# A change to a kernel

A Trainium2 kernel in Tile for eight cores. Each change is traced through the code before it is run; then its result is given, and at the end why.

## The inputs

From the reference program:

~~~python
kernel_name = 'mk_adj_ffn_d1_adj_r2_12a894'
_drawn_inputs = setup_float32
def setup_float32(seed: int=0):
    np.random.seed(seed)
    _w = jnp.asarray
    def _rec_inputs():
        import jax
        import jax.numpy as jnp
        _gk = jax.random.key(0)
        x = -0.0005207 + 1.001 * jax.random.normal(jax.random.fold_in(_gk, 1), (4096, 128), jnp.float32)
        _a = jax.random.bernoulli(jax.random.fold_in(_gk, 2), 0.00195312, (4096, 4096))
        _af = _a.astype(jnp.float32)
        adj = _af
        return (x, adj)
    x, adj = _rec_inputs()
    def _L0_gnn_setup():
        import jax, jax.numpy as jnp
        import numpy as np
        N, M, D = (4096, 4096, 128)
        GAMMA = 0.1
        NEG = -9000000000000000.0
        XAVIER_GAIN = 1.414
        key = jax.random.key(0)
        k1, k2, k3, k4, k5 = jax.random.split(key, 5)
        input1 = jax.random.normal(k1, (N, D), dtype=jnp.float32)
        input2 = jax.random.normal(k2, (M, D), dtype=jnp.float32)
        adj = (jax.random.uniform(k3, (N, M)) < 0.004).astype(jnp.float32)
        std = XAVIER_GAIN * float(np.sqrt(2.0 / (D + 1)))
        a1 = jax.random.normal(k4, (D, 1), dtype=jnp.float32) * std
        a2 = jax.random.normal(k5, (D, 1), dtype=jnp.float32) * std
        return {'input1': input1, 'input2': input2, 'adj': adj, 'a1': a1, 'a2': a2}
    _L0_gnn_all = _L0_gnn_setup()
    _L0_gnn_in = {k: v for k, v in _L0_gnn_all.items() if k in ('input2', 'a1', 'a2')}
    del _L0_gnn_all
    def _L0_ffn_setup():
        import jax, jax.numpy as jnp
        import numpy as np
        IN_CH = 128
        OUT_CH = 128
        key = jax.random.key(0)
        kx, kw, kb = jax.random.split(key, 3)
        x = jax.random.normal(kx, (8, 2048, IN_CH), dtype=jnp.float32)
        bound = 1.0 / np.sqrt(IN_CH)
        weight = jax.random.uniform(kw, (OUT_CH, IN_CH), dtype=jnp.float32, minval=-bound, maxval=bound)
        bias = jax.random.uniform(kb, (OUT_CH,), dtype=jnp.float32, minval=-bound, maxval=bound)
        return {'x': x, 'weight': weight, 'bias': bias}
    _L0_ffn_all = _L0_ffn_setup()
    _L0_ffn_in = {k: v for k, v in _L0_ffn_all.items() if k in ('weight', 'bias')}
    del _L0_ffn_all
    return {'x': x, 'adj': adj, 'L0_gnn_input2': _L0_gnn_in['input2'], 'L0_gnn_a1': _L0_gnn_in['a1'], 'L0_gnn_a2': _L0_gnn_in['a2'], 'L0_ffn_weight': _L0_ffn_in['weight'], 'L0_ffn_bias': _L0_ffn_in['bias']}
def setup_float32(seed=0):
    import zlib
    import numpy as np
    out = dict(_drawn_inputs(seed))
    spreads = {}
    factors = {'L0_ffn_bias': 3.466}
    for name, (base, spread) in spreads.items():
        noise = np.random.default_rng([zlib.crc32(name.encode()), seed]).standard_normal(out[name].shape)
        drawn = base * np.exp(spread * noise) if base else spread * noise
        out[name] = jnp.asarray(drawn.astype(out[name].dtype))
    for name, factor in factors.items():
        out[name] = (out[name] * factor).astype(out[name].dtype)
    return out
def setup_inputs():
    return {k: jnp.asarray(v).astype(jnp.bfloat16) for k, v in setup_float32(0).items()}
~~~

## The kernel

This version passes the check below.

~~~python
import math
import concourse.bass as bass
import concourse.tile as tile
from concourse import mybir
from concourse.masks import make_identity
BF = mybir.dt.bfloat16
F32 = mybir.dt.float32
I32 = mybir.dt.int32
ALU = mybir.AluOpType
ACT = mybir.ActivationFunctionType
AX = mybir.AxisListType
ET = mybir.EngineType
PSUM = bass.MemoryType.PSUM
N_IT = 4
N_JT = 32
LOG_SCALE = 72.0 * math.log(2.0)
LN_EPS = 1e-5
T_LIMIT = 20.0
RHO_LIMIT = 2.0 ** 25
NEG_BIG = -3.0e38
DEN_TINY = 2.0 ** -110
SETS = (range(0, 7), range(7, 12), range(12, 17), range(17, 22), range(22, 27), range(27, 32))
D1, P, A, D2, D3, D4 = SETS
CUT = 12
def input_shard_spec():
    return {
        "x": (("core_a", "core_b", "hbm"), None),
        "adj": (("core_a", "core_b", "hbm"), None),
    }
def kernel(tc, ins, outs):
    nc = tc.nc
    x, adj, vin = ins["x"], ins["adj"], ins["L0_gnn_input2"]
    a1, a2, wf, bias = ins["L0_gnn_a1"], ins["L0_gnn_a2"], ins["L0_ffn_weight"], ins["L0_ffn_bias"]
    out = outs[0]
    with (
        tc.tile_pool(name="const", bufs=1) as cp,
        tc.tile_pool(name="big", bufs=1) as bp,
        tc.tile_pool(name="work", bufs=2) as wp,
        tc.tile_pool(name="dram", bufs=1, space=bass.MemoryType.DRAM) as dp,
        tc.tile_pool(name="tp", bufs=2, space=PSUM) as tpp,
        tc.tile_pool(name="acc", bufs=1, space=PSUM) as accp,
        tc.tile_pool(name="misc", bufs=1, space=PSUM) as mp,
        tc.manual_schedule(engines={ET.PE, ET.DVE, ET.Activation, ET.SP, ET.Pool}),
    ):
        nc.scalar.preload_act_table_set("natural_log_exp_and_others")
        xs = cp.tile([128, N_IT, 128], BF, name="xs")
        nc.sync.dma_start(out=xs[:], in_=x[:, :].rearrange("(t p) d -> p t d", p=128))
        a1s = cp.tile([128, 1], BF, name="a1s")
        a2s = cp.tile([128, 1], BF, name="a2s")
        nc.scalar.dma_start(out=a1s[:], in_=a1[:, :])
        nc.scalar.dma_start(out=a2s[:], in_=a2[:, :])
        ws = cp.tile([128, 128], BF, name="ws")
        nc.scalar.dma_start(out=ws[:], in_=wf[:, :])
        bs = cp.tile([1, 128], BF, name="bs")
        nc.scalar.dma_start(out=bs[:], in_=bias[:].rearrange("(a d) -> a d", a=1))
        vT = [bp.tile([128, 1, 2048], BF, name=f"vT{h}") for h in range(2)]
        for h in range(2):
            nc.sync.dma_start_transpose(out=vT[h][:], in_=vin[h * 2048:(h + 1) * 2048, :])
        PIECES = {it: (((0, N_JT),) if it == 2 else ((0, CUT), (CUT, N_JT))) for it in range(N_IT)}
        aTt = {}
        for it in range(N_IT):
            for lo, hi in PIECES[it]:
                aTt[it, lo] = bp.tile([128, hi - lo, 128], BF, name=f"aT{it}_{lo}")
                nc.sync.dma_start_transpose(out=aTt[it, lo][:], in_=adj[it * 128:(it + 1) * 128, lo * 128:hi * 128])
        def aT(it, lo, hi):
            for a, b in PIECES[it]:
                if a <= lo and hi <= b:
                    return aTt[it, a][:, lo - a:hi - a, :]
        warm = cp.tile([128, 128], BF, name="warm")
        nc.vector.memset(warm[:], 1.0)
        ones = cp.tile([128, 512], BF, name="ones")
        nc.vector.memset(ones[:], 1.0)
        nls = cp.tile([128, 1], F32, name="nls")
        nc.vector.memset(nls[:], -LOG_SCALE)
        epsc = cp.tile([128, 1], F32, name="epsc")
        nc.vector.memset(epsc[:], LN_EPS)
        tiny = cp.tile([128, 1], F32, name="tiny")
        nc.vector.memset(tiny[:], 1e-30)
        tinyd = cp.tile([128, 1], F32, name="tinyd")
        nc.vector.memset(tinyd[:], DEN_TINY * 2.0 ** 40)
        ident = cp.tile([128, 128], BF, name="ident")
        make_identity(nc, ident[:])
        identf = cp.tile([128, 128], F32, name="identf")
        make_identity(nc, identf[:])
        va = []
        for g in range(4):
            vg = bp.tile([128, 8, 130], BF, name=f"va{g}")
            nc.gpsimd.memset(vg[:, :, 128:130], 1.0)
            va.append(vg)
        wm = accp.tile([128, 512], F32, name="wm", tag="acc2")
        for _ in range(42):
            nc.tensor.matmul(wm[:, 0:128], lhsT=warm[:], rhs=warm[:], start=True, stop=True)
        ea = cp.tile([128, N_JT], F32, name="ea")
        eb = cp.tile([128, N_JT], F32, name="eb")
        t_all = cp.tile([128, N_JT], F32, name="t_all")
        t2 = cp.tile([128, N_JT], F32, name="t2")
        tps = mp.tile([128, N_JT], F32, name="tps", tag="m")
        tvs, accs = {}, {}
        def v_cols(jt):
            return vT[jt // 16][:, 0, (jt % 16) * 128:(jt % 16) * 128 + 128]
        def v_dot(g):
            for jt in range(g * 8, g * 8 + 8):
                nc.tensor.matmul(tps[:, jt:jt + 1], lhsT=v_cols(jt), rhs=a2s[:],
                                 start=(jt == 0), stop=(jt % 8 == 7), skip_group_check=True)
        def v_back(g):
            tvs[g] = tpp.tile([128, 1024], BF, name="tv", tag="tp")
            for b in range(8):
                nc.tensor.transpose(tvs[g][:, b * 128:(b + 1) * 128], v_cols(g * 8 + b), ident[:])
        def v_aug(g):
            nc.scalar.activation(va[g][:, :, 0:128], tvs[g][:].rearrange("p (b d) -> p b d", b=8), ACT.Copy)
        def v_exp(h):
            hs = slice(h * 16, (h + 1) * 16)
            nc.scalar.activation(ea[:, hs], tps[:, hs], ACT.Exp, bias=nls[:])
            nc.scalar.activation(eb[:, hs], tps[:, hs], ACT.Exp, bias=nls[:], scale=0.2)
        def product(it, jts, lhs, reg, first, last):
            if it not in accs:
                accs[it] = accp.tile([128, 512], F32, name=f"acc{it}", tag=f"acc{it}")
            for jt in jts:
                nc.tensor.matmul(accs[it][:, reg * 256:reg * 256 + 129], lhsT=lhs(jt),
                                 rhs=va[jt // 8][:, jt % 8, 0:129],
                                 start=(first and jt == 0), stop=(last and jt == N_JT - 1), skip_group_check=True)
        LO, HI = range(0, CUT), range(CUT, N_JT)
        def agg(it, jts=range(N_JT)):
            product(it, jts, lambda jt: aT(it, jt, jt + 1)[:, 0, :], 0, True, True)
        a1r = cp.tile([128, 128], BF, name="a1r")
        a1f = cp.tile([128, 1], F32, name="a1f")
        st = cp.tile([128, N_IT, 6], F32, name="st")
        mv = cp.tile([128, N_IT, 2], F32, name="mv")
        rs = cp.tile([128, N_IT], F32, name="rs")
        xn = cp.tile([128, N_IT, 128], BF, name="xn")
        xT = cp.tile([128, 512], BF, name="xT")
        rho = cp.tile([128, 512], BF, name="rho")
        chk = cp.tile([128, 2], F32, name="chk")
        xmb = cp.tile([128, N_IT, 128], F32, name="xmb")
        x0 = cp.tile([128, N_IT, 128], F32, name="x0")
        us = [bp.tile([128, len(r), 512], BF, name=f"u{r[0]}") for r in SETS]
        def u(jt):
            for r, t in zip(SETS, us):
                if jt in r:
                    return t[:, jt - r[0], :]
        def upper(eng, jts):
            for jt in jts:
                eng.tensor_scalar(out=u(jt), in0=rho[:], scalar1=ea[:, jt:jt + 1], scalar2=eb[:, jt:jt + 1],
                                  op0=ALU.mult, op1=ALU.max)
        def upper_act(jts):
            lrs = [wp.tile([128, 512], F32, name="lr", bufs=4) for _ in jts]
            for jt, lr in zip(jts, lrs):
                nc.scalar.activation(lr[:], sp[:], ACT.Relu, bias=t_all[:, jt:jt + 1])
            for jt, lr in zip(jts, lrs):
                nc.scalar.activation(u(jt), lr[:], ACT.Exp, scale=0.8, bias=t2[:, jt:jt + 1])
        for t in range(N_IT):
            nc.vector.bn_stats(out=st[:, t, :], in_=xs[:, t, :])
        for t in range(N_IT):
            nc.vector.bn_aggr(out=mv[:, t, :], in_=st[:, t, :])
        nc.scalar.activation(rs[:], mv[:, :, 1], ACT.Ln, bias=epsc[:])
        nc.scalar.activation(rs[:], rs[:], ACT.Exp, scale=-0.5)
        wst = cp.tile([128, 1], F32, name="wst")
        wc = cp.tile([128, 128], BF, name="wc")
        nc.scalar.activation(wc[:], ws[:], ACT.Copy, scale=1.0 / 128.0, accum_out=wst[:])
        nc.gpsimd.tensor_scalar(out=wc[:], in0=ws[:], scalar1=wst[:], scalar2=None, op0=ALU.subtract)
        nc.vector.tensor_copy(out=a1f[:], in_=a1s[:])
        nc.vector.tensor_scalar(out=a1r[:], in0=ones[:, 0:128], scalar1=a1f[:], scalar2=None, op0=ALU.mult)
        for t in range(N_IT):
            nc.vector.tensor_scalar(out=xn[:, t, :], in0=xs[:, t, :], scalar1=mv[:, t, 0:1], scalar2=rs[:, t:t + 1],
                                    op0=ALU.subtract, op1=ALU.mult)
        def center(its):
            for it in its:
                nc.vector.tensor_scalar(out=x0[:, it, :], in0=xs[:, it, :], scalar1=mv[:, it, 0:1], scalar2=None,
                                        op0=ALU.subtract)
        misc = accp.tile([128, 512], F32, name="misc", tag="acc3")
        bb = cp.tile([128, 128], F32, name="bb")
        wT = cp.tile([128, 128], BF, name="wT")
        nc.tensor.matmul(misc[:, 128:256], lhsT=ones[0:1, 0:128], rhs=bs[:], start=True, stop=True)
        v_back(0)
        tx = tpp.tile([128, 1024], BF, name="tx", tag="tp")
        for t in range(N_IT):
            nc.tensor.transpose(tx[:, t * 128:(t + 1) * 128], xn[:, t, :], ident[:])
        nc.vector.tensor_copy(out=xT[:], in_=tx[:, 0:512])
        v_dot(0)
        v_dot(1)
        sp = mp.tile([128, 512], F32, name="sp", tag="sp")
        nc.tensor.matmul(sp[:], lhsT=a1r[:], rhs=xT[:], start=True, stop=True)
        nc.scalar.activation(bb[:], misc[:, 128:256], ACT.Copy)
        v_aug(0)
        v_exp(0)
        center(range(0, 2))
        for it in range(N_IT):
            nc.vector.tensor_scalar(out=xmb[:, it, :], in0=bb[:], scalar1=mv[:, it, 0:1], scalar2=None, op0=ALU.add)
        nc.scalar.activation(rho[:], sp[:], ACT.Exp, scale=0.8, accum_out=chk[:, 0:1])
        upper(nc.vector, range(0, 2))
        v_dot(2)
        v_dot(3)
        v_back(1)
        v_exp(1)
        nc.scalar.activation(t_all[:], tps[:], ACT.Copy)
        nc.vector.tensor_scalar(out=t2[:], in0=t_all[:], scalar1=0.2, scalar2=-LOG_SCALE, op0=ALU.mult, op1=ALU.add)
        v_aug(1)
        upper(nc.gpsimd, P)
        v_back(2)
        okc = cp.tile([128, 2], BF, name="okc")
        flag = cp.tile([1, 1], I32, name="flag")
        nc.vector.tensor_reduce(out=chk[:, 1:2], in_=t_all[:], axis=AX.X, op=ALU.max, apply_absolute_value=True)
        upper(nc.vector, range(2, 3))
        nc.vector.tensor_scalar(out=okc[:, 0:1], in0=chk[:, 1:2], scalar1=T_LIMIT, scalar2=None, op0=ALU.is_le)
        nc.vector.scalar_tensor_tensor(out=okc[:, 1:2], in0=chk[:, 0:1], scalar=RHO_LIMIT, in1=okc[:, 0:1],
                                       op0=ALU.is_le, op1=ALU.mult)
        nc.tensor.matmul(misc[0:1, 0:1], lhsT=okc[:, 1:2], rhs=ones[:, 0:1], start=True, stop=True)
        upper(nc.vector, range(3, 4))
        nc.vector.tensor_scalar(out=flag[:], in0=misc[0:1, 0:1], scalar1=127.5, scalar2=None, op0=ALU.is_lt)
        upper(nc.vector, D1[4:])
        v_back(3)
        agg(0, LO)
        tw = tpp.tile([128, 1024], BF, name="tw", tag="tp")
        nc.tensor.transpose(tw[:, 0:128], wc[:], ident[:])
        v_aug(2)
        v_aug(3)
        upper_act(A[:2])
        nc.scalar.activation(wT[:], tw[:, 0:128], ACT.Copy)
        upper_act(A[2:])
        unsafe = nc.values_load(flag[0:1, 0:1], engines=[ET.DVE, ET.SP, ET.Activation], min_val=0, max_val=1)
        with tc.If(unsafe > 0):
            t_dram = dp.tile([4096], F32, name="t_dram")
            m_dram = dp.tile([512], F32, name="m_dram")
            with tc.tile_pool(name="slow", bufs=1) as fp:
                nc.sync.dma_start(out=t_dram[:].rearrange("(c p) -> p c", p=128), in_=t_all[:])
                s_bc = fp.tile([128, 512], F32, name="s_bc")
                nc.scalar.activation(s_bc[:], sp[:], ACT.Copy)
                t_bc = fp.tile([128, 1024], F32, name="t_bc")
                rows = fp.tile([128, 1024], BF, name="rows")
                pen = fp.tile([128, 1024], F32, name="pen")
                mt = fp.tile([128, N_IT, 4], F32, name="mt")
                for g in range(4):
                    gs = slice(g * 1024, (g + 1) * 1024)
                    nc.sync.dma_start(out=t_bc[:], in_=t_dram[gs].rearrange("(a n) -> a n", a=1).broadcast_to([128, 1024]))
                    for it in range(N_IT):
                        nc.sync.dma_start(out=rows[:], in_=adj[it * 128:(it + 1) * 128, gs])
                        nc.vector.tensor_scalar(out=pen[:], in0=rows[:], scalar1=0.0, scalar2=NEG_BIG,
                                                op0=ALU.is_le, op1=ALU.mult)
                        nc.vector.tensor_tensor(out=pen[:], in0=pen[:], in1=t_bc[:], op=ALU.add)
                        nc.vector.tensor_reduce(out=mt[:, it, g:g + 1], in_=pen[:], axis=AX.X, op=ALU.max)
                mt2 = fp.tile([128, N_IT], F32, name="mt2")
                nc.vector.tensor_reduce(out=mt2[:], in_=mt[:], axis=AX.X, op=ALU.max)
                nc.sync.dma_start(out=m_dram[:].rearrange("(t p) -> p t", p=128), in_=mt2[:])
                m = fp.tile([128, 512], F32, name="m")
                nc.sync.dma_start(out=m[:], in_=m_dram[:].rearrange("(a n) -> a n", a=1).broadcast_to([128, 512]))
                nc.vector.tensor_tensor(out=m[:], in0=m[:], in1=s_bc[:], op=ALU.add)
                nc.vector.scalar_tensor_tensor(out=m[:], in0=m[:], scalar=0.2, in1=m[:], op0=ALU.mult, op1=ALU.max)
                for jt in range(N_JT):
                    z = fp.tile([128, 512], F32, name="z")
                    nc.vector.tensor_scalar(out=z[:], in0=s_bc[:], scalar1=t_all[:, jt:jt + 1], scalar2=None, op0=ALU.add)
                    nc.vector.scalar_tensor_tensor(out=z[:], in0=z[:], scalar=0.2, in1=z[:], op0=ALU.mult, op1=ALU.max)
                    nc.vector.tensor_tensor(out=z[:], in0=z[:], in1=m[:], op=ALU.subtract)
                    nc.vector.tensor_scalar(out=z[:], in0=z[:], scalar1=0.0, scalar2=-200.0, op0=ALU.min, op1=ALU.max)
                    nc.scalar.activation(z[:], z[:], ACT.Exp, bias=nls[:])
                    nc.vector.tensor_copy(out=u(jt), in_=z[:])
        ys, qs = {}, {}
        def epi_y(it):
            qs[it] = wp.tile([128, 2], F32, name="q", bufs=4)
            ys[it] = wp.tile([128, 128], F32, name="y", bufs=4)
            nc.scalar.activation(ys[it][:], accs[it][:, 0:128], ACT.Copy, scale=0.9)
            last = it == N_IT - 1
            nc.scalar.activation(qs[it][:, 0:1], accs[it][:, 128:129], ACT.Ln, scale=0.1 * (1.0 if last else 2.0 ** 40),
                                 bias=tiny[:])
            if last:
                nc.scalar.activation(qs[it][:, 0:1], qs[it][:, 0:1], ACT.Exp, scale=-1.0)
            nc.gpsimd.tensor_tensor(out=ys[it][:], in0=ys[it][:], in1=x0[:, it, :], op=ALU.add)
        mine = bp.tile([128, N_IT, 128], BF, name="mine")
        every = bp.tile([128, N_IT, 1024], BF, name="every")
        w = [bp.tile([128, N_JT, 128], BF, name=f"w{it}") for it in range(N_IT)]
        def weights(it, lo, hi):
            for r, t in zip(SETS, us):
                if lo in r:
                    nc.vector.tensor_tensor(out=w[it][:, lo:hi, :], in0=aT(it, lo, hi),
                                            in1=t[:, lo - r[0]:hi - r[0], it * 128:(it + 1) * 128], op=ALU.min)
        def att(it, jts):
            product(it, jts, lambda jt: w[it][:, jt, :], 1, False, True)
        N_ALT = 2
        zs, rss, svs, zTs = {}, {}, {}, {}
        incs = []
        def epi_c(it):
            q, den = qs[it], accs[it][:, 384:385]
            if it < N_IT - 1:
                nc.scalar.activation(q[:, 1:2], den, ACT.Ln, bias=tinyd[:], scale=2.0 ** 40)
                nc.scalar.activation(q[:, 1:2], q[:, 1:2], ACT.Exp, scale=-1.0, bias=q[:, 0:1])
            else:
                nc.vector.tensor_scalar(out=q[:, 1:2], in0=den, scalar1=DEN_TINY, scalar2=q[:, 0:1],
                                        op0=ALU.max, op1=ALU.mult)
                nc.vector.reciprocal(out=q[:, 1:2], in_=q[:, 1:2])
        def epi_z(it):
            z = zs[it] = wp.tile([128, 128], F32, name="z", bufs=4)
            if it < N_ALT:
                cn = wp.tile([128, 128], F32, name="cn")
                nc.scalar.activation(cn[:], accs[it][:, 256:384], ACT.Copy, scale=qs[it][:, 1:2])
                nc.gpsimd.tensor_tensor(out=z[:], in0=cn[:], in1=ys[it][:], op=ALU.add)
            else:
                nc.vector.scalar_tensor_tensor(out=z[:], in0=accs[it][:, 256:384], scalar=qs[it][:, 1:2],
                                               in1=ys[it][:], op0=ALU.mult, op1=ALU.add)
            nc.gpsimd.tensor_tensor(out=xmb[:, it, :], in0=z[:], in1=xmb[:, it, :], op=ALU.add)
        def epi_bn(it):
            svs[it] = wp.tile([128, 8], F32, name="sv", bufs=4)
            nc.vector.bn_stats(out=svs[it][:, 0:6], in_=zs[it][:])
        def epi_ag(it):
            nc.vector.bn_aggr(out=svs[it][:, 6:8], in_=svs[it][:, 0:6])
        def epi_t(it):
            t = tpp.tile([128, 512], F32, name="zT", tag="tp")
            nc.tensor.transpose(t[:, 0:128], zs[it][:], identf[:])
            zTs[it] = wp.tile([128, 128], BF, name="zTs", bufs=4)
            nc.scalar.activation(zTs[it][:], t[:, 0:128], ACT.Copy)
        def epi_r(it):
            r = rss[it] = wp.tile([128, 1], F32, name="rr", bufs=4)
            nc.scalar.activation(r[:], svs[it][:, 7:8], ACT.Ln, bias=epsc[:])
            nc.scalar.activation(r[:], r[:], ACT.Exp, scale=-0.5)
        def epi_f(it):
            nc.tensor.matmul(accs[it][:, 0:128], lhsT=zTs[it][:], rhs=wT[:], start=True, stop=True)
        def wts(it, r):
            weights(it, r[0], r[-1] + 1)
        def step(it, r):
            wts(it, r)
            att(it, r)
        def upper_safe(r):
            with tc.If(unsafe == 0):
                upper(nc.vector, r)
        step(0, D1)
        agg(0, HI)
        upper_safe(D2)
        step(0, D2)
        agg(1, LO)
        step(1, D1)
        upper_safe(D3)
        agg(1, HI)
        step(0, D3)
        step(1, D2)
        step(1, D3)
        upper_safe(D4)
        center(range(2, N_IT))
        epi_y(0)
        epi_y(1)
        step(0, A)
        step(0, P)
        step(0, D4)
        epi_c(0)
        epi_z(0)
        step(1, A)
        step(1, P)
        step(1, D4)
        epi_c(1)
        epi_z(1)
        agg(2)
        epi_y(2)
        step(2, D1)
        epi_t(0)
        epi_bn(0)
        epi_ag(0)
        epi_r(0)
        step(2, P)
        epi_f(0)
        epi_t(1)
        epi_bn(1)
        epi_ag(1)
        epi_r(1)
        step(2, A)
        epi_f(1)
        with tc.collective(replica_groups=[list(range(8))], shared_outs=[every[:]], sems=N_IT) as cc:
            def epi_o(it):
                if it < N_ALT:
                    fr = wp.tile([128, 128], F32, name="fr")
                    nc.scalar.activation(fr[:], accs[it][:, 0:128], ACT.Copy, scale=rss[it][:])
                    nc.gpsimd.tensor_tensor(out=mine[:, it, :], in0=fr[:], in1=xmb[:, it, :], op=ALU.add)
                else:
                    nc.vector.scalar_tensor_tensor(out=mine[:, it, :], in0=accs[it][:, 0:128], scalar=rss[it][:],
                                                   in1=xmb[:, it, :], op0=ALU.mult, op1=ALU.add)
                incs.append(cc.remote_dma_broadcast_einops(every[:, it], mine[:, it], remote_sem=cc.sems[it],
                                                           repeat="R (a b) f -> S (R a) (b f)", sizes={"a": 16, "b": 8}))
            epi_o(0)
            epi_o(1)
            step(2, D2)
            step(2, D3)
            step(2, D4)
            epi_c(2)
            agg(3, LO)
            step(3, D1)
            epi_z(2)
            epi_bn(2)
            epi_ag(2)
            step(3, P)
            epi_t(2)
            epi_r(2)
            agg(3, HI)
            epi_f(2)
            epi_y(3)
            step(3, A)
            step(3, D2)
            step(3, D3)
            epi_o(2)
            step(3, D4)
            epi_c(3)
            epi_z(3)
            epi_t(3)
            epi_bn(3)
            epi_ag(3)
            epi_r(3)
            epi_f(3)
            epi_o(3)
            for it in range(N_IT):
                cc.wait_inc(cc.sems[it], incs[it], acquire=[every[:, it]])
                nc.sync.dma_start(out=out[:, :].rearrange("(r t a b) d -> t r a (b d)", r=8, a=16, b=8)[it],
                                  in_=every[:, it])
~~~

## The check

Each version is built for the chip and then run in the instruction-level simulator with its race detector on. The run must end, and the outputs must be finite and agree with the reference within bounds. A version can fail by a data race, a semaphore race, a deadlock, NaN or inf, wrong values, a read of memory that it has not written, or a refusal by the build. The simulator fills memory that was never written with NaN and refuses most reads of bytes that still belong to an earlier tile. Tile gives a tile its slot at its first write; tiles of one tag take their slots in the order in which the code first writes them, while other ready work may be reordered; a deadlock over slots is found when the kernel is built.

## Change 1, to the kernel above

~~~diff
--- before.py
+++ after.py
@@ -197,6 +197,7 @@
         v_aug(1)
         upper(nc.gpsimd, P)
         v_back(2)
+        agg(0, LO)
         okc = cp.tile([128, 2], BF, name="okc")
         flag = cp.tile([1, 1], I32, name="flag")
         nc.vector.tensor_reduce(out=chk[:, 1:2], in_=t_all[:], axis=AX.X, op=ALU.max, apply_absolute_value=True)
@@ -209,7 +210,6 @@
         nc.vector.tensor_scalar(out=flag[:], in0=misc[0:1, 0:1], scalar1=127.5, scalar2=None, op0=ALU.is_lt)
         upper(nc.vector, D1[4:])
         v_back(3)
-        agg(0, LO)
         tw = tpp.tile([128, 1024], BF, name="tw", tag="tp")
         nc.tensor.transpose(tw[:, 0:128], wc[:], ident[:])
         v_aug(2)
@@ -331,34 +331,39 @@
         step(0, D3)
         step(1, D2)
         step(1, D3)
-        upper_safe(D4)
-        center(range(2, N_IT))
+        step(0, A)
+        step(1, A)
+        step(0, P)
+        step(1, P)
         epi_y(0)
         epi_y(1)
-        step(0, A)
-        step(0, P)
+        upper_safe(D4)
+        agg(2)
+        epi_y(2)
         step(0, D4)
         epi_c(0)
         epi_z(0)
-        step(1, A)
-        step(1, P)
         step(1, D4)
         epi_c(1)
         epi_z(1)
-        agg(2)
-        epi_y(2)
+        center(range(2, N_IT))
         step(2, D1)
-        epi_t(0)
+        step(2, P)
+        step(2, A)
+        step(2, D2)
+        step(2, D3)
+        step(2, D4)
         epi_bn(0)
         epi_ag(0)
-        epi_r(0)
-        step(2, P)
-        epi_f(0)
-        epi_t(1)
         epi_bn(1)
         epi_ag(1)
+        epi_t(0)
+        epi_r(0)
+        epi_t(1)
         epi_r(1)
-        step(2, A)
+        epi_c(2)
+        agg(3, LO)
+        epi_f(0)
         epi_f(1)
         with tc.collective(replica_groups=[list(range(8))], shared_outs=[every[:]], sems=N_IT) as cc:
             def epi_o(it):
@@ -373,26 +378,21 @@
                                                            repeat="R (a b) f -> S (R a) (b f)", sizes={"a": 16, "b": 8}))
             epi_o(0)
             epi_o(1)
-            step(2, D2)
-            step(2, D3)
-            step(2, D4)
-            epi_c(2)
-            agg(3, LO)
             step(3, D1)
+            step(3, P)
+            agg(3, HI)
             epi_z(2)
             epi_bn(2)
             epi_ag(2)
-            step(3, P)
             epi_t(2)
             epi_r(2)
-            agg(3, HI)
-            epi_f(2)
             epi_y(3)
             step(3, A)
             step(3, D2)
+            epi_f(2)
             step(3, D3)
+            step(3, D4)
             epi_o(2)
-            step(3, D4)
             epi_c(3)
             epi_z(3)
             epi_t(3)
~~~

### Trace

1. The diff, hunk by hunk.
 - Hunk 1 adds `agg(0, LO)` after `v_back(2)`: first write of `acc0`, reading `va[0]`, `va[1]` and `aT(0, 0..11)`.
 - Hunk 2 removes the later `agg(0, LO)`.
 - Hunk 3 reorders the steps of rows 0 and 1. It moves `upper_safe(D4)`, `agg(2)`, `epi_y(2)` and `center(range(2, N_IT))`, puts all of row 2's steps before the collective, and moves `epi_bn/ag/t/r/f` of rows 0 and 1, `epi_c(2)` and `agg(3, LO)`. Tags touched include `tp`, `acc2`, `acc3`, `sv`, `rr`, `zTs`, `q` and `y`.
 - Hunk 4 reorders rows 2 and 3 inside the collective: `step(3, P)`, `agg(3, HI)`, `epi_f(2)`, `epi_o(2)`, `step(3, D4)`.

2. Hunk 1: are the operands ready for `agg(0, LO)`? `LO` is 0..11, so `jt // 8` is 0 for trips 0..7 and 1 for trips 8..11. `v_aug(0)` and `v_aug(1)` both precede it, and column 128 comes from `memset(vg[:, :, 128:130], 1.0)`. The left operand is `aTt[0, 0]`, loaded near the top. All are written before the read.

3. Can the earlier `agg(0, LO)` on the tensor queue block something it depends on? After it come the `okc` matmul into `misc` and `v_back(3)`. `agg` waits for the adjacency transpose, the memset of `vg`, `v_aug(0)` and `v_aug(1)`, none of which needs `okc`, `flag` or `tv3`. The `tp` order stays tv0, tx, tv1, tv2, tv3, tw; tv3 needs tv1 released by `v_aug(1)`, already issued. The wait is only longer, so no cycle forms.

4. Accumulation bits in hunks 1 and 3. Region 1 (columns 256..384) never has `start=True`; it relies on `agg`'s `jt == 0` matmul. The Trainium skill's PSUM page says that such a first matmul clears the whole bank's bits over the quadrants written, and that later ones overwrite where the bit is clear, then add. For each row the `jt == 0` matmul still precedes every `att`: `agg(0, LO)` before `step(0, D1)`, `agg(1, LO)` before `step(1, D1)`, `agg(2)` before `step(2, D1)`, `agg(3, LO)` before `step(3, D1)`. The new order A, P, D4 only permutes sums.

5. Are all `u` pieces written before their new readers? `step(0, A)` reads what `upper_act(A)` wrote and `step(0, P)` what `upper(nc.gpsimd, P)` wrote, both early. `upper_safe(D4)` now stands before `step(0, D4)`, the first reader of 27..31. D2 and D3 are unchanged. That holds on the safe path, and the slow path writes all 32.

6. Hunk 3: what does `epi_y(2)` read? It scales `accs[2][:, 0:128]` after a full `agg(2)`, then runs `nc.gpsimd.tensor_tensor(out=ys[it][:], in0=ys[it][:], in1=x0[:, it, :], op=ALU.add)` with `it` = 2. Who writes `x0[:, 2, :]`? Only `center` writes `x0`. `center(range(0, 2))` fills rows 0 and 1. Rows 2 and 3 are filled by `center(range(2, N_IT))`, formerly before `epi_y(0)`, now after `epi_z(1)`. In the new order `epi_y(2)` comes before `epi_c(0)`, so it comes before that `center`.

7. Could dependency tracking turn the two around? Dependencies follow the code order: the Pool read comes first and the Vector write second, so the edge is write-after-read and `center` waits for the read. The read of 128 floats per partition at `x0[:, 2, :]` therefore meets memory that nothing wrote. `x0` is the only tile of its tag in `cp`, the first pool opened, so no earlier tile's data is there; the simulator's fill is NaN. This happens on every schedule, and `unsafe` plays no part. `epi_y(3)`, in the collective, is after `center` and reads valid data. Rows 0 and 1 are also fine.

8. Where would it lead? `ys[2]` enters `epi_z(2)`, then `bn_stats`, the transpose and `mine[:, 2, :]`. The bad read itself is earlier than any of those.

9. Remaining places. `acc3` needs `misc` finished; its last readers, `bb` and `flag`, precede `agg(3, LO)`. `zT` tiles 0 and 1 use the two `tp` slots, each drained by its own Copy in `epi_t`, so zT 2 gets one. `epi_f(0)` clears bank bits only after `epi_z(0)` read region 1, and no further `att(0)` follows. `sv`, `rr`, `zTs`, `z`, `q`, `y` have four buffers for four rows. In hunk 4, `epi_f(2)` follows `epi_t(2)` and `epi_o(2)` follows `epi_f(2)` and `epi_r(2)`. None of these fails.

10. Weighing: one fault, certain on every schedule: `epi_y(2)` reads `x0[:, 2, :]` before its only writer. No build rule in the printed lines bars it, and no cycle or race precedes it. The forecast is a failure as a read of never-written memory, with NaN in row 2's output as the other name the same fault could get.

Verdict before the run: it reads memory that it has not written, or goes out of bounds (chance of passing: 3 in 100).

### Result

The version read memory that it had not written, or went out of bounds.

~~~text
concourse.bass_interp.WorkerFailure: Worker process crashed during simulation: 1 (exit code 1), 2 (exit code 1), 3 (exit code 1), 4 (exit code 1), 5 (exit code 1), 6 (exit code 1), 7 (exit code 1), 8 (exit code 1)
Worker 1 raised RuntimeError: Attempt to read data for sbuf tensor x0_233 (id: 46) accessed memory that's uninitialized
(The other workers' errors are in this exception's `raised`, and on stderr.)
~~~

## Trying a fix

Steps 6 and 7 found this fault: `x0_233` in worker 1's message is the tile `x0`, and the uninitialized read fits `epi_y(2)` at `x0[:, 2, :]`. A repair must put `center(range(2, N_IT))` before `epi_y(2)`; directly after `agg(2)` keeps the new step order.

~~~diff
--- before.py
+++ after.py
@@ -340,4 +340,5 @@
         upper_safe(D4)
         agg(2)
+        center(range(2, N_IT))
         epi_y(2)
         step(0, D4)
@@ -347,5 +348,4 @@
         epi_c(1)
         epi_z(1)
-        center(range(2, N_IT))
         step(2, D1)
         step(2, P)
~~~

Both remaining rows of `x0` are now written from `xs` and `mv`, ready since the start, before `epi_y(2)` and `epi_y(3)` read them. The move adds no tile and no slot wait: the Vector queue runs `center` before `weights(0, 27, 32)`, and it depends on nothing later. What remains is a second fault behind the first, in the reordered row 2 and 3 work or the collective; the slot orders and accumulation bits there show none. Chance of passing: 92 in 100.

The patched version passed the check.

The run confirms that the patched version passes the check as a whole, in the simulator (it was not run on a chip). The patch cures the fault: both rows are written before they are read. The "must" above is too strict for row 3: only row 2 of `x0` has to be filled before `epi_y(2)`, and row 3 before `epi_y(3)`. It gives up only the late place of `center`, behind the Vector work of `step(0, D4)` and `step(1, D4)`. The old place before `epi_y(0)` would also serve. No hunk of the change was tested alone.

## Why change 1 failed

The rule that decides the case is that memory must be written before it is read. It comes from the stated check, and Tile keeps to it only if the write stands first in the code. In the kernel before the change, the call of `center` before `epi_y(0)` gave that order. A chip would be harmed as well (not run): by the code, row 2 would add whatever SBUF held in place of the centred input.

The trace in hindsight. The forecast was right. Step 6 decided it by asking who writes `x0[:, 2, :]`, and step 7 added why scheduling cannot rescue the read. Both hold. The last sentence of step 4 is wrong, without effect on the verdict: the change permutes no sum, because rows 0 and 1 keep the order D1, D2, D3, A, P, D4 and rows 2 and 3 keep D1, P, A, D2, D3, D4. The trace named no second fault, and none showed: the failing run stopped at the `x0` read and settled nothing about the later work, but the patched version keeps the rest of the reordering and passed. That bears out the conclusions of steps 2 to 5 and 9 in the simulator only.

To carry over. When a reorder moves a helper that fills part of a buffer, list every reader of those rows and check that each still comes after the fill in code order, because Tile turns a read issued first into a write-after-read edge and not into a wait for the data.
